# A change to a kernel

A Trainium2 kernel in Tile. Each change is traced through the code before it is run; then its result is given, and at the end why.

## The inputs

From the reference program:

~~~python
kernel_name = 'mk_xattn_seq_d1_seqx_r4_c0a098'
~~~

The reference program's inputs, by name, type and shape:

~~~text
x: float32 [2, 1024, 256]
ctx_768: float32 [2, 154, 192]
L0_xattn_ln1_g: float32 [256]
L0_xattn_ln1_b: float32 [256]
L0_xattn_ln2_g: float32 [256]
L0_xattn_ln2_b: float32 [256]
L0_xattn_ln3_g: float32 [256]
L0_xattn_ln3_b: float32 [256]
L0_xattn_sa_wq: float32 [256, 1024]
L0_xattn_sa_wk: float32 [256, 1024]
L0_xattn_sa_wv: float32 [256, 1024]
L0_xattn_sa_wo: float32 [1024, 256]
L0_xattn_sa_bo: float32 [256]
L0_xattn_ca_wq: float32 [256, 1024]
L0_xattn_ca_wk: float32 [192, 1024]
L0_xattn_ca_wv: float32 [192, 1024]
L0_xattn_ca_wo: float32 [1024, 256]
L0_xattn_ca_bo: float32 [256]
L0_xattn_ff_w1: float32 [256, 2048]
L0_xattn_ff_b1: float32 [2048]
L0_xattn_ff_w2: float32 [1024, 256]
L0_xattn_ff_b2: float32 [256]
~~~

## The kernel

This version passes the check below. Parts that the changes do not touch are left out, as marked.

~~~python
from contextlib import ExitStack
import concourse.bass as bass
import concourse.tile as tile
from concourse import mybir
from concourse.masks import make_identity
from concourse._compat import with_exitstack
F32 = mybir.dt.float32
AF = mybir.ActivationFunctionType
ALU = mybir.AluOpType
AX = mybir.AxisListType
P = 128
EPS = 1e-5
@with_exitstack
def tile_transformer_block(ctx: ExitStack, tc: tile.TileContext, a: dict, out: bass.AP):
# ... lines 15 to 17 left out
    B, S, D = x.shape
    T, DC = cond.shape[1:]
    DA = w["sa_wq"].shape[1]
    DF = w["ff_w2"].shape[0]
    DH = 64
    NPAIR = DA // (2 * DH)
    NQ = 4
    HP = NPAIR // NQ
    NT = S // P
    GT = 4
    NG = NT // GT
    NC = D // P
    HR = P // 2
    NH = D // HR
    CC = DC // 2
    KP = T // 2
    KB = 32
    NB = -(-T // KB)
    VC = 2 * P
    HB = 512
    QG = 2 * KB
    TP = NB * KB
    NM = P // QG
    QH = S // 2
    GH = QH // QG
    NK = HB // KB
    TG = HB // T
    NF = DF // P
    SH = GH // 2
# ... lines 47 to 49 left out
    const = ctx.enter_context(tc.tile_pool(name="const", bufs=1))
    one = ctx.enter_context(tc.tile_pool(name="one", bufs=1))
    wpool = ctx.enter_context(tc.tile_pool(name="w", bufs=1))
    p2 = ctx.enter_context(tc.tile_pool(name="p2", bufs=2))
    small = ctx.enter_context(tc.tile_pool(name="small", bufs=4))
    pt_ = ctx.enter_context(tc.tile_pool(name="pt", bufs=2))
    pp_ = ctx.enter_context(tc.tile_pool(name="pp", bufs=7))
    ps_m = ctx.enter_context(tc.tile_pool(name="ps_m", bufs=2, space=bass.MemoryType.PSUM))
    ps_o = ctx.enter_context(tc.tile_pool(name="ps_o", bufs=2, space=bass.MemoryType.PSUM))
    dram = ctx.enter_context(tc.tile_pool(name="dram", bufs=1, space=bass.MemoryType.DRAM))
    scored = ExitStack()
    ps_s = scored.enter_context(tc.tile_pool(name="ps_s", bufs=2, space=bass.MemoryType.PSUM))
    def mm_tile(name):
        return ps_m.tile([P, HB], F32, tag="mm", name=name)
    def sum_tile(name):
        return ps_o.tile([P, HB], F32, tag="po", name=name)
    xt = {
        (b, g): const.tile([P, GT, D], F32, tag=f"x{b}{g}", name=f"x{b}{g}")
        for b in range(B) for g in range(NG)
    }
    def load_x(queue, b, t):
        queue.dma_start(
            out=xt[b, t // GT][:, t % GT:t % GT + 2, :],
# ... lines 73 to 76 left out
    n_of = {n: w[n].shape[0] // (HR if n in twice else P) for n in names}
    n_rows = sum(n_of.values())
    cols = const.tile([P, n_rows], F32, tag="cols", name="cols")
# ... lines 80 to 86 left out
    rows = pp_.tile([n_rows - n_cols, P], F32, tag="P", name="rows")
    for t in range(0, NT // 2, 2):
        load_x(nc.sync, 0, t)
        load_x(nc.scalar, 0, NT // 2 + t)
    for n in names[:2]:
        for r0 in range(0, P, HR):
            (nc.scalar if n == names[0] else nc.sync).dma_start(
                out=cols[r0:r0 + HR, row_of[n]:row_of[n] + NH],
                in_=w[n].rearrange("(r p) -> p r", p=HR),
            )
    bias = {}
    def load_bias(n):
        bias[n] = one.tile([P, D], F32, tag="bias", name=n)
        nc.sync.dma_start(out=bias[n], in_=w[n].partition_broadcast(P))
    def load_rows(pool, tag, name, src, p, queue=nc.sync):
        c = src.shape[0] // p
        t = pool.tile([p, c, src.shape[1]], F32, tag=tag, name=name)
        queue.dma_start(out=t, in_=src.rearrange("(c p) f -> p c f", p=p))
        return t
    def load_slice(name, c0, n, p):
# ... lines 107 to 112 stand in the diff
            nc.sync.dma_start(out=t[r0:r0 + HR], in_=own.rearrange("(c p) f -> p c f", p=HR))
# ... lines 114 to 120 stand in the diff
    def load_ahead_parts():
        def tile_of_x(t):
            nc.sync.dma_start(
                out=xt[B - 1, t // GT][:, t % GT, :], in_=x[B - 1, t * P:(t + 1) * P, :])
        tiles = [lambda t=t: tile_of_x(t) for t in tile_order("sa")]
        slots = [u * 2 * SH + n for u in range(1, 3) for n in (0, 1, 4, 5)]
        return dict(zip(slots, tiles))
    def load_out(kind, b, g):
        t = wo[kind, b, g] = p2.tile([P, HP, D], F32, tag="wo", name=f"{kind}_wo{b}_{g}")
# ... lines 130 to 137 stand in the diff
        for f in range(0, P, p):
            nc.sync.dma_start(out=own[:, f:f + p], in_=w[n].rearrange("(r p) -> r p", p=p))
    cn = []
    for b in range(B):
        cn.append(pp_.tile([KP, 2, DC], F32, tag="P", name=f"cn{b}"))
        nc.sync.dma_start(out=cn[b], in_=cond[b].rearrange("(t p) d -> p t d", p=KP))
    load_bias("sa_bo")
    power = const.tile([P, 2], F32, tag="power", name="power")
    nc.gpsimd.memset(power, -0.5)
    ident = const.tile([P, P], F32, tag="ident", name="ident")
# ... lines 148 to 154 stand in the diff
    def turn_rows():
        pt = spare["bank"]("p_rows")
        nc.tensor.transpose(
            pt[:, :n_rows - n_cols], rows, ident[:n_rows - n_cols, :n_rows - n_cols]
        )
        return lambda: nc.scalar.copy(cols[:, n_cols:], pt[:, :n_rows - n_cols])
    def turn_context(b):
        pc = spare["bank"](f"pc{b}")
        for c in range(2):
            for i in range(2):
                nc.tensor.transpose(
                    pc[:CC, c * T + i * KP:c * T + (i + 1) * KP],
                    cn[b][:, i, c * CC:(c + 1) * CC], ident[:KP, :KP],
                )
        return lambda: nc.scalar.copy(
            ctxT[:, :, b * TP:b * TP + T], pc[:CC, :2 * T].rearrange("p (c k) -> p c k", c=2)
        )
    ends = const.tile([P, DA // 2], F32, tag="ends", name="ends")
    hT, vs, qk, oT = {}, {}, {}, {}
    spare = {"bank": mm_tile, "out": mm_tile, "turned": False}
    added = set()
    def norm_pieces(kind, b, first=False):
        ln = {"sa": "ln1", "ca": "ln2", "ff": "ln3"}[kind]
        g0, b0 = row_of[ln + "_g"], row_of[ln + "_b"]
        st = {}
        nh = NC if kind == "ff" else NH
# ... lines 181 to 188 stand in the diff
            nc.vector.bn_stats(s6, xt[b, order[t] // GT][:, order[t] % GT, :])
            nc.vector.bn_aggr(st["mv", t // 2 * 2][:, t % 2, :], s6)
        def deviation(t):
            mv = st["mv", t]
            var = small.tile([P, 2], F32, tag="var", name=f"var_{ln}_{b}_{t}")
            (nc.vector if first else nc.gpsimd).tensor_scalar(
                var, mv[:, :, 1], EPS, 1.0, op0=ALU.add, op1=ALU.mult
            )
            rstd = small.tile([P, 2], F32, tag="rstd", name=f"rstd_{ln}_{b}_{t}")
            nc.gpsimd.tensor_tensor(rstd, var, power, ALU.pow)
            st["rstd", t] = rstd
        def normalize(t):
            rstd = st["rstd", t]
            off = small.tile([P, 2], F32, tag="off", name=f"off_{ln}_{b}_{t}")
            nc.vector.scalar_tensor_tensor(
                off, st["mv", t][:, :, 0], -1.0, rstd, op0=ALU.mult, op1=ALU.mult
            )
            pool, tag = (one, "xn") if narrow(kind, b) and not first else (pp_, "P")
            xn = pool.tile([P, nh, 2, D // nh], F32, tag=tag, name=f"xn_{ln}_{b}_{t}")
            st["xn", t] = xn
            for i in range(2):
                xs = xt[b, order[t + i] // GT][:, order[t + i] % GT, :]
                xs, own = xs.rearrange("p (c d) -> p c d", c=nh), xn[:, :, i, :]
                if (kind, b) == ("ff", B - 1):
                    soon.append(lambda own=own, xs=xs, i=i: nc.scalar.activation(
                        own, xs, AF.Identity, bias=off[:, i:i + 1], scale=rstd[:, i:i + 1]))
                elif not narrow(kind, b) or first and i == 1:
# ... lines 216 to 220 left out
        def turn(t):
            n = 2 if first else 1
            bank = mm_tile if first and t == 2 else spare["bank"]
            ph = [bank(f"ph_{ln}_{b}_{t}_{i}") for i in range(n)]
            for i in range(2 * D // P):
                nc.tensor.transpose(
                    ph[i * n * P // (2 * D)][:, i % (2 * D // P // n) * P:][:, :P],
                    st["xn", t].rearrange("p c i d -> p (c i d)")[:, i * P:(i + 1) * P], ident)
            def store():
                k = NC * 2 * P // nh
                for c in range(nh):
                    own = st["hT"][:, c, t // 2 * k:(t // 2 + 1) * k]
                    turned = ph[c * n // nh][:, c % (nh // n) * k:][:, :k]
# ... lines 234 to 256 left out
        later.extend(lambda t=t: add(t) for t in range(NT))
        if b == B - 1 and kind != "ff":
            later.append(lambda: load_bias({"sa": "ca_bo", "ca": "ff_b2"}[kind]))
    def norm_beside(kind, b):
        after = {"sa": None, "ca": "sa", "ff": "ca"}[kind]
# ... lines 262 to 264 left out
        for fns, first in ((turn, 3), (stats, 0), (deviation, 1), (normalize, 2)):
            for i, fn in enumerate(fns):
                t = i if fns is stats else 2 * i + 1
                lag.setdefault(first + t // n, []).append((fn, fns is turn))
        for k in range(NT // n + 3):
            tiles = tile_order(kind)[k * n:(k + 1) * n]
            needs = [(after, b, half, t) for half in range(NQ) for t in tiles if after]
            def step(fns):
                done = [fn() for fn, _ in fns]
                return next((fn for fn in done if fn), None)
            parts = [lag[k]]
            if kind == "ca" and b == B - 1 or kind == "ff" and b < B - 1:
                parts = [[f for f in lag[k] if f[1] == turns] for turns in (True, False)]
            for fns in parts:
                if fns:
                    side.append(
                        (any(turns for _, turns in fns), needs, lambda fns=fns: step(fns)))
        if not narrow(kind, b):
            side.append((False, (), lambda: add_biases(kind, b)))
    def two_banks(name):
        return [mm_tile(f"{name}_{r}") for r in range(2)]
    def project_both(pq, wt, h, m, t0=0, n=S // 2, at=0):
        for c in range(NH):
            for f in range(0, P, m):
                for r in range(2):
                    own = slice(r * HR, (r + 1) * HR)
                    nc.tensor.matmul(
                        pq[r][f:f + m, at:at + n], lhsT=wt[own, c, f:f + m],
                        rhs=h[own, c, t0:t0 + n], start=(c == 0), stop=(c == NH - 1),
                        tile_position=(r * HR, f),
                    )
    def take_both(dst, pq, mul=None, t0=0, n=S // 2, shared=False):
        for r in range(2):
            k0, own = r * S // 2 + t0, pq[r][:, :n]
            if mul is not None:
                if shared and r:
                    nc.vector.tensor_scalar(
                        dst[:, k0:k0 + n], own, mul, 1.0, op0=ALU.mult, op1=ALU.mult)
                else:
                    nc.scalar.activation(dst[:, k0:k0 + n], own, AF.Copy, scale=mul)
                continue
            dk = dst.rearrange("p (h n j) -> p n h j", h=2, j=KB)[:, k0 // QG:(k0 + n) // QG]
            own = own.rearrange("p (n h j) -> p n h j", h=2, j=KB)
            if shared and r:
# ... lines 309 to 341 stand in the diff
    def self_unit(b, pr):
# ... lines 343 to 349 stand in the diff
        project_both(pq, wsl["sa", pr, "q"], hT["sa", b], m, t0, S // 2 - t0)
        return lambda: take_both(qk["sa", b, pr][0], pq, scale, t0, S // 2 - t0)
    def self_pieces(b, pr):
        def q():
# ... lines 354 to 371 stand in the diff
        for e in range(2):
            for i in range(HP):
                nc.tensor.matmul(
                    py[:, e * D:(e + 1) * D], lhsT=o[:, i, (t + e) * P:(t + e + 1) * P],
                    rhs=wo[kind, b, g][:, i, :], start=(i == 0), stop=(i == HP - 1),
                )
        xs = xt[b, t // GT][:, t % GT:t % GT + 2, :].rearrange("p t d -> p (t d)")
        def add():
# ... lines 380 to 383 left out
    def out_rounds(b, g, tiles):
        o = oT["sa", b, g]
        py = [bank(f"pr{b}_{g}_{t}") for bank, t in zip([sum_tile] * 2 + [mm_tile] * 2, tiles)]
        def cross(pair, swapped):
            for i in range(HP):
                for f in range(0, P, KB):
                    for r in (1, 0):
                        at = 2 * pair + (r ^ swapped)
                        own, t0 = slice(r * HR, (r + 1) * HR), tiles[at] * P + f
                        nc.tensor.matmul(
                            py[at][f:f + KB, :D], lhsT=o[own, i, t0:t0 + KB],
                            rhs=wo["sa", b, g][own, i, :],
                            start=swapped == 0 and i == 0, stop=swapped == 1 and i == HP - 1,
                            tile_position=(r * HR, f), skip_group_check=True)
        def second(pair):
            seen = small.tile([1, 1], F32, tag="seen", name=f"seen{b}_{g}_{tiles[2 * pair]}", bufs=1)
            nc.scalar.copy(seen, py[2 * pair][:1, :1])
            cross(pair, 1)
        def add(at):
            t = tiles[at]
            xs = xt[b, t // GT][:, t % GT, :]
            nc.vector.tensor_tensor(xs, py[at][:, :D], xs, ALU.add)
            added.add(("sa", b, g, t))
        for pair in range(2):
            cross(pair, 0)
        return [lambda pair=pair: second(pair) for pair in range(2)], [
            lambda at=at: add(at) for at in range(4)]
    def out_order(kind):
        return [t for t in tile_order("ff" if kind == "ca" else "ca") if t % 2 == 0]
    def scores(u, q, k, g):
        sc = ps_s.tile([P, 2, HB], F32, tag="s", name=f"s_{u}")
        for a4 in range(4):
            a2, h = divmod(a4, 2)
            for j in range(2):
                r = slice(j * DH, (j + 1) * DH)
                c = g * QG + a2 * KB
                nc.tensor.matmul(
                    sc[a4 * KB:(a4 + 1) * KB, j, :], lhsT=q[r, c:c + KB],
                    rhs=k[r, h * HB:(h + 1) * HB], start=True, stop=True,
                    tile_position=(j * DH, a4 * KB),
# ... lines 424 to 427 left out
    def exponents(u, sc, st, i, between=()):
        pr = pp_.tile([P, 2, HB], F32, tag="P", name=f"p_{u}")
# ... lines 430 to 437 left out
    def exchange(st, last=False):
# ... lines 439 to 449 left out
    def denominators(u, st, dd):
# ... lines 451 to 453 left out
        nc.gpsimd.tensor_tensor(zz, ee, st[:, :, 1].rearrange("p s i j -> p s (i j)"), ALU.mult)
# ... lines 455 to 457 left out
    def weigh(po, v, pT, t):
        for e in range(2):
            for a2 in range(2):
                r = slice(a2 * QG, (a2 + 1) * QG)
                n = 2 * t + (e ^ a2)
                for d in range(0, 2 * DH, KB):
                    nc.tensor.matmul(
                        po[a2][d:d + KB, :QH // 2],
                        lhsT=v[r, t, e, d:d + KB], rhs=pT[r, d // DH * NK + n, :],
                        start=(t == 0 and e == 0), stop=(t == NT - 1 and e == 1),
                        tile_position=(a2 * QG, d),
                    )
    work, outs = [], []
    side, lates = [], []
    stores, adds = [], []
    later, soon = [], []
    def run(piece):
        done = piece()
        if done is not None:
            (adds if getattr(done, "adds", False) else stores).append(done)
    def flush(queue):
        for fn in queue:
            fn()
        queue.clear()
    def run_work(n, n_side, bank=None, n_sum=0):
        while n > 0 and work:
            n -= work[0].banks
            run(work.pop(0))
        for _ in range(min(n_side, len(side))):
            needs_bank, needs, fn = side[0]
            if needs_bank and not bank and n <= 0 or not added.issuperset(needs):
                break
            if needs_bank and not bank:
                n -= 1
            spare["bank"] = bank or mm_tile
            run(fn)
            side.pop(0)
        for i in range(min(max(n, 0) + n_sum, len(outs))):
            spare["out"] = mm_tile if i < n else sum_tile
            run(outs.pop(0))
    def out_pieces(kind, b, half, tiles):
# ... lines 499 to 504 stand in the diff
        v = slot[p]
        v["rd"] = small.tile([P, 4], F32, tag="rd", name=f"rd_{p}")
        nc.vector.reciprocal(v["rd"], v["den"])
    def weighted(p, i, js=(0, 1)):
        v = slot[p]
        pr = v["members"][i]
        for j in js:
# ... lines 512 to 522 left out
        pr = v["members"][i]
# ... lines 524 to 526 left out
    def turn_group(p, i):
        if p < 0:
            return
        h, g = divmod(p, SH)
        if g == 0 and i == 0:
            halves[h] = pt_.tile([P, 2 * NK, QH // 2], F32, tag="pT", name=f"pT_{h}")
        c = (2 * g + i) * KB
        nc.vector.transpose(
            halves[h][:, :, c:c + KB],
# ... lines 536 to 539 left out
    def softmax_steps(p):
        before, older = slot.get(p - 1), slot.get(p - 2)
# ... lines 542 to 544 left out
        if before:
            before["dd"] = differences(p - 1, before["st"])
    def softmax_join(p):
        if p in slot:
            v = slot[p]
            v["ee"], v["den"] = denominators(p, v["st"], v["dd"])
    def self_values(h, part):
        b, pr = units[h // 2]
        if part == 0:
            halves[h, "po"] = [sum_tile(f"po_{h}_{a2}") for a2 in range(2)]
            if pr % HP == 0 and h % 2 == 0:
# ... lines 556 to 562 stand in the diff
        def store():
            for a2 in range(2):
                nc.scalar.copy(
                    dst.rearrange("p (g a i) -> p g a i", a=2, i=KB)[:, :, a2, :],
                    po[a2][:, :QH // 2].rearrange("p (g i) -> p g i", i=KB),
                )
        return store
# ... lines 570 to 576 stand in the diff
        if p >= 2:
            reciprocals(p - 2)
        maxima(sc[1], st, 1)
        def then(between, taken):
            members = [exponents(f"{p}_0", sc[0], st, 0, between[:1])]
            for fn in between[1:]:
                fn()
            softmax_steps(p)
            members.append(exponents(f"{p}_1", sc[1], st, 1))
# ... lines 586 to 588 left out
            exchange(st, p == SA - 1)
            slot[p] = {"st": st, "members": members}
            turn_group(p - 3, 1)
            for fn in taken:
                fn()
            if p >= 2:
                turn_group(p - 2, 0)
        return then
    held, kept, rounds = [], [], []
# ... lines 598 to 631 stand in the diff
    CG = [(t, min(TG, NT - t)) for t in range(0, NT, TG)]
    CA = len(CG) * NU
    crossed, pTc = {}, {}
    def cross_queries(b, pr, m=P, bank=mm_tile, tag="QT"):
        q = qk["ca", b, pr] = p2.tile([P, S], F32, tag=tag, name=f"q_ca{b}_{pr}")
        pq = [bank(f"pq_ca{b}_{pr}_{r}") for r in range(2)]
        project_both(pq, wsl["ca", pr, "q"], hT["ca", b], m)
        return lambda: take_both(q, pq, scale)
    def load_keys(pr, n):
        t = load_rows(wpool, "ck", f"ca_wk_{pr}", w["ca_wk"][:, pr * P:(pr + n) * P], CC)
        for i in range(n):
            wsl["ca", pr + i, "k"] = t[:, :, i * P:(i + 1) * P]
    def context_keys(pr, bank):
        pk = bank(f"pk_{pr}")
        for c in range(2):
            nc.tensor.matmul(
# ... lines 648 to 654 stand in the diff
        for c in range(2):
            nc.sync.dma_start(out=t[:, c], in_=own[:, c])
        wsl["ends"] = t
    vd = {
        (b, pr): dram.tile([TP, VC], F32, name=f"vd{b}_{pr}")
        for b in range(B) for pr in range(0, NPAIR, 2)
    }
    def context_ends():
        pe = mm_tile("pe")
        for c in range(2):
            for b in range(B):
                for half in range(2):
                    r0 = (2 * b + half) * KB
                    nc.tensor.matmul(
                        pe[r0:r0 + KB, :], lhsT=ctxT[:, c, (b + 1) * TP - KB:(b + 1) * TP],
                        rhs=wsl["ends"][:, c, half, :], start=(c == 0), stop=(c == 1),
                        tile_position=(0, r0),
                    )
        def keep(b, pr):
            half, c0 = divmod(pr * P, DA // 2)
            last = (2 * b + half) * KB
            nc.sync.dma_start(out=vd[b, pr][P:, :], in_=ends[last:last + KB, c0:c0 + VC])
        def store():
            nc.scalar.copy(ends, pe)
            later.extend(
                lambda b=b, pr=pr: [keep(b, pr), keep(b, pr + 2)]
                for b in range(B) for pr in range(0, NPAIR, 4))
        return store
    def context_values(b, pr, bank=mm_tile):
        v = vs["ca", b, pr // 2] = pt_.tile([P, NB, VC], F32, tag="V", name=f"v_ca{b}_{pr}")
        pv = bank(f"pv_ca{b}_{pr}")
        for c in range(2):
            nc.tensor.matmul(
                pv[:, :VC], lhsT=ctxT[:, c, b * TP:b * TP + P],
                rhs=wsl["ca", pr, "v"][:, c, :], start=(c == 0), stop=(c == 1),
            )
        def store():
            own = one.tile([P, VC], F32, tag="own_v", name=f"own_v{b}_{pr}")
            nc.scalar.copy(own, pv[:, :VC])
            later.insert(0, lambda: nc.sync.dma_start(out=vd[b, pr][:P, :], in_=own))
# ... lines 695 to 699 left out
            later.insert(2, lambda: back(0))
            later.insert(3, lambda: back(2))
        return store
    def cross_pieces(b, pr):
        return [
            costing(2, lambda: cross_queries(b, pr, KB)),
            costing(2, lambda: cross_queries(*units[1], KB, tag="KT")),
        ]
    def cross_first(c):
# ... lines 709 to 715 stand in the diff
                r = slice(j * DH, (j + 1) * DH)
                nc.tensor.matmul(
                    sc[:, j, i * T:(i + 1) * T], lhsT=q[r, (t0 + i) * P:(t0 + i + 1) * P],
                    rhs=k[r, :], start=True, stop=True,
                )
        neg = small.tile([P, 2, 4], F32, tag="zz", name=f"neg_{c}")
        nc.vector.tensor_reduce(
            neg[:, :, :nt], sc[:, :, :nt * T].rearrange("p j (i k) -> p j i k", k=T), AX.X, ALU.max,
            negate=True,
        )
        def then(between=None):
            pr_ = pp_.tile([P, 2, TG, NB * KB], F32, tag="P", name=f"p_{c}")
            nc.gpsimd.memset(pr_[:, :, :, T:], 0.0)
            den = small.tile([P, 2, TG], F32, tag="den", name=f"den_{c}")
            for j in range(2):
                if j and between:
                    between()
                for i in range(nt):
                    nc.scalar.activation(
                        pr_[:, j, i, :T], sc[:, j, i * T:(i + 1) * T], AF.Exp,
                        bias=neg[:, j, i:i + 1], accum_out=den[:, j, i:i + 1],
                    )
            def late():
                rden = small.tile([P, 2, TG], F32, tag="rden", name=f"rden_{c}")
                nc.vector.reciprocal(rden[:, :, :nt], den[:, :, :nt])
                for j in range(2):
                    for i in range(nt):
                        nc.gpsimd.tensor_scalar(
                            pr_[:, j, i, :T], pr_[:, j, i, :T], rden[:, j, i:i + 1], 1.0,
# ... lines 745 to 749 left out
    def cross_turn(c):
        ui, n = divmod(c, len(CG))
        t0, nt = CG[n]
        pr_ = crossed.pop(c)
        for j in range(2):
            nc.vector.transpose(
                pTc["ring"][:, ui % 3, :, j, t0 * KB:(t0 + nt) * KB].rearrange(
# ... lines 757 to 759 left out
    def cross_values(ui, banks):
        b, pr = units[ui]
        v, v0 = vs["ca", b, pr // 2], pr % 2 * P
        if pr % HP == 0:
            oT["ca", b, pr // HP] = pt_.tile([P, HP, S], F32, tag="oT", name=f"o_ca{b}_{pr}")
        po = [bank(f"poc_{ui}_{a4}") for a4, bank in enumerate(banks)]
# ... lines 766 to 792 left out
    NPR = B * 2
    BT = S // 4
    FU = NPR * NF
    wsum, wh, ub, psum, pools = {}, {}, {}, {}, {}
    def hold_gated():
# ... lines 798 to 809 left out
        parts = [
# ... lines 811 to 813 left out
        parts.extend(lambda f=f: part2(f) for f in range(0, NF, 2))
        return w1, w2, parts
    def part_tile(name):
        return pools["f"].tile([P, HB], F32, tag="f", name=name)
    def weight_sums(n):
        if n == 0:
            for i in (1, 2):
                wsum[i] = p2.tile([P, DF], F32, tag="KT", name=f"w1s{i}")
        if n == DF // (2 * P):
            wsum[4] = p2.tile([P, DF], F32, tag="QT", name="w1s4")
        f = n * 2 * P % DF
        own = slice(f, f + 2 * P)
        (g0, a0), (g1, a1) = ([w1[:, c, h, own] for h in (1, 0)] for c in range(NC))
# ... lines 827 to 835 left out
    def token_sums(pair):
        b, t0 = divmod(pair * 2 * BT, S)
        h = hT["ff", b]
        own = [[h[:, c, t0 + j * BT:t0 + (j + 1) * BT] for j in range(2)] for c in range(NC)]
        t = pp_.tile([P, 3, BT], F32, tag="P", name=f"hs{pair}")
# ... lines 841 to 848 left out
    def product(n, i, into, first):
        pair, f = divmod(n, NF)
        own = slice(f * P, (f + 1) * P)
        lhs = {
            1: w1[:, 0, 1, own], 2: w1[:, 1, 1, own], 3: wsum[4][:, own], 4: w1[:, 1, 0, own],
            5: wsum[1][:, own], 6: wsum[2][:, own], 7: w1[:, 0, 0, own],
        }[i]
        nc.tensor.matmul(
            into[:, :BT], lhsT=lhs, rhs=wh[pair][i], start=first, stop=True,
            skip_group_check=True)
    def gate_first(n):
        pair, f = divmod(n, NF)
# ... lines 861 to 868 stand in the diff
        own = pp_.tile([P, 4, BT], F32, tag="P", name=f"own{n}")
        pa = mm_tile(f"pa{n}")
        psum[n] = (pa, part_tile(f"pb{n}"), part_tile(f"pc{n}"), own)
        product(n, 1, pa, True)
        nc.scalar.copy(own[:, 0, :], pa[:, :BT])
        if n:
            gate_last(n - 1)
        product(n, 6, psum[n][1], True)
        nc.vector.tensor_tensor(own[:, 1, :], psum[n][1][:, :BT], own[:, 0, :], ALU.add)
        product(n, 5, psum[n][2], True)
        nc.vector.tensor_tensor(own[:, 2, :], psum[n][2][:, :BT], own[:, 0, :], ALU.add)
    def biases(n):
        c = row_of["ff_b1"] + n % NF
        return cols[:, c:c + 1], cols[:, c + NF:c + NF + 1]
    def gate_second(n):
        pair, f = divmod(n, NF)
        pa, pb, pc, own = psum[n]
        ba, bg = biases(n)
        product(n, 2, pa, False)
        nc.scalar.activation(own[:, 3, :], pa[:, :BT], AF.Gelu, bias=bg)
        product(n, 7, pb, False)
        nc.vector.scalar_tensor_tensor(
            own[:, 2, :], pb[:, :BT], ba, own[:, 2, :], op0=ALU.add, op1=ALU.add)
        product(n, 3, pc, False)
        nc.vector.tensor_tensor(own[:, 1, :], pc[:, :BT], own[:, 1, :], ALU.add)
        nc.scalar.activation(own[:, 1, :], own[:, 1, :], AF.Gelu, bias=bg)
        nc.gpsimd.tensor_tensor(ub[pair][1][:, f, :], own[:, 2, :], own[:, 1, :], ALU.mult)
    def gate_last(n):
        pair, f = divmod(n, NF)
        pa, pb, pc, own = psum.pop(n)
        product(n, 4, pb, False)
        nc.vector.scalar_tensor_tensor(
            own[:, 0, :], pb[:, :BT], biases(n)[0], own[:, 0, :], op0=ALU.add, op1=ALU.add)
        nc.gpsimd.tensor_tensor(ub[pair][0][:, f, :], own[:, 0, :], own[:, 3, :], ALU.mult)
        if f == NF - 1:
            early, late = (1, 4, 2), (5, 6, 3, 7)
            if pair == NPR - 1:
                sums.extend((pair, i, m) for m in early for i in range(TF))
                sums.extend((pair, i, m) for i in range(TF) for m in late)
            else:
                sums.extend((pair, i, m) for i in range(TF) for m in early + late)
    sums, summed = [], {}
    half = {}
    def hold_sums():
        wx = pt_.tile([P, 2 * NK, QH // 2], F32, tag="pT", name="wx").rearrange("p a b -> p (a b)")
        n2 = NF // 2 * BT
        half["t"] = {
            i: wpool.tile([P, NF // 2, P], F32, tag=tag, name=f"w2s{i}", bufs=2 if tag == "wq" else 1)
# ... lines 917 to 943 left out
    def partial(pair, i, m):
        if m == 1:
            bank = mm_tile if pair == NPR - 1 and i else sum_tile
            summed[pair, i] = [bank(f"pf{pair}_{i}_{r}") for r in range(2)]
        into, own = summed[pair, i]
        at = {2: 0, 3: 1, 4: 2, 5: 3}.get(m)
# ... lines 950 to 985 left out
    with tc.manual_schedule():
        stats, deviation, normalize, turn = norm_pieces("sa", 0, True)
        spare["bank"] = sum_tile
        def emit(*pieces):
            for piece in pieces:
                run(piece)
            flush(stores)
        self_unit(*units[0])
        own = [ps_s.tile([P, 2, HB], F32, tag="s", name=f"first_{r}") for r in range(2)]
        banks = {"q": [own[r][:, 0, :] for r in range(2)], "k": [own[r][:, 1, :] for r in range(2)]}
        def part(what, i):
            at = banks[what] if i < 2 else banks["k2"]
            project_both(at, wsl["sa", 0, what], hT["sa", 0], P, i * P, P, i % 2 * P)
        def take(what, i):
            at = banks[what] if i < 2 else banks["k2"]
            take_both(qk["sa", 0, 0]["qk".index(what)], at, scale if what == "q" else None,
                      i * P, 2 * P, shared=True)
        for _ in range(27):
# ... lines 1004 to 1008 left out
        part("q", 0)
        part("k", 0)
# ... lines 1011 to 1014 left out
        part("q", 1)
        emit(normalize[3])
        copies()
        part("k", 1)
        copies = turn[3]()
        banks["k2"] = two_banks("first_k")
        part("k", 2)
# ... lines 1022 to 1024 left out
        part("k", 3)
        take("k", 2)
        load_keys(0, 3)
        ahead = load_ahead_parts()
        ahead[0] = lambda: load_weights("sa", units[1][1], "k")
        ahead[1] = lambda: load_weights("sa", units[1][1], "q")
        side.append((True, (), lambda: together(*(lambda b=b: turn_context(b) for b in range(B)))))
        side.append((True, (), lambda: context_keys(0, sum_tile)))
        side.append((True, (), lambda: together(*(
# ... lines 1034 to 1040 stand in the diff
            if p in (3 * SH, 2 * SH * (NPAIR + 1) + SH):
                norm_beside("sa" if p == 3 * SH else "ca", int(p == 3 * SH))
            if p == SA - SH:
                work.extend(held)
                held.clear()
            ui, n = divmod(p, 2 * SH)
# ... lines 1047 to 1053 stand in the diff
                adds.pop(0)()
            adds.extend(taken[2:])
            flush(kept)
            if later and (p < 4 or n in (2, 4, 6) and p < SA - 2):
                later.pop(0)()
            if p in ahead:
# ... lines 1060 to 1084 stand in the diff
        for c in range(CA):
            if c == 0:
                pTc["ring"] = pt_.tile(
                    [P, 2 * NK, QH // 2], F32, tag="pT", name="pT_ca"
                ).rearrange("p a b -> p (a b)")[:, :3 * 2 * NB * NT * KB].rearrange(
                    "p (u n j q) -> p u n j q", u=3, n=NB, j=2)
            if c == SH:
                out_pieces("sa", B - 1, NQ - 1, out_order("sa"))
                w1, w2, parts = hold_gated()
                add_biases("ca", 0)
                others = later[:] + [lambda: None] * (len(parts) - len(later))
                later[:] = [fn for pair in zip(parts, others) for fn in pair] + others[len(parts):]
            ui, n = divmod(c, len(CG))
            nxt = units[ui + 1] if ui + 1 < NU else None
            if n == 0:
                cross_beside(ui)
            elif n == 1 and 1 <= ui < NU - 2:
                load_weights("ca", units[ui + 2][1], "q")
            elif n == 2 and nxt and ui:
                load_weights("ca", nxt[1], "v")
            flush(adds)
            between = None
            if c < 2:
                if c == 0:
                    turn_group(SA - 3, 1)
                reciprocals(SA + c - 2)
                factors(SA + c - 2)
            then = cross_first(c)
            if c < 2:
                weighted(SA + c - 2, 0)
                weighted_beside(SA + c - 2, 1)
                if c == 0:
                    slot[SA - 1]["dd"] = differences(SA - 1, slot[SA - 1]["st"])
                    between = lambda: softmax_join(SA - 1)
            flush(stores)
            flush(lates)
            if n == 0 and ui > 1:
                own, between = cross_values(ui - 2, [mm_tile] * 2 + [sum_tile] * 2)
                lates.append(then(between))
                own()
            else:
                lates.append(then(between))
            if c < 2:
                turn_group(SA + c - 2, 0)
                turn_group(SA + c - 2, 1)
# ... lines 1130 to 1171 left out
        pools["f"] = ctx.enter_context(
            tc.tile_pool(name="ps_f", bufs=4, space=bass.MemoryType.PSUM))
        flush(adds)
        for k in range(2 * FU):
# ... lines 1176 to 1208 left out
            pair, at = divmod(k - 5, 2 * NF)
# ... lines 1210 to 1243 left out
~~~

## The check

Each version is built for the chip and then run in the instruction-level simulator with its race detector on. The run must end, and the outputs must be finite and agree with the reference within bounds. A version can fail by a data race, a semaphore race, a deadlock, NaN or inf, wrong values, a read of memory that it has not written, or a refusal by the build. The simulator fills memory that was never written with NaN and refuses most reads of bytes that still belong to an earlier tile. Tile gives a tile its slot at its first write; tiles of one tag take their slots in the order in which the code first writes them, while other ready work may be reordered; a deadlock over slots is found when the kernel is built.

## Change 1, to the kernel above

~~~diff
--- before.py
+++ after.py
@@ -107,6 +107,14 @@
         own = w[name][:, c0:c0 + n]
         if p != HR:
             return load_rows(wpool, name[3:], f"{name}_{c0}", own, p)
+        if n == VC:
+            t = wpool.tile([P, NH, n], F32, tag=name[3:], name=f"{name}_{c0}")
+            own = own.rearrange("(c p) f -> p c f", p=HR)
+            return t, [
+                lambda r0=r0, c=c: nc.sync.dma_start(
+                    out=t[r0:r0 + HR, c:c + 2, :], in_=own[:, c:c + 2, :])
+                for c in range(0, NH, 2) for r0 in range(0, P, HR)
+            ]
         t = wpool.tile(
             [P, NH, n], F32, tag=name[3:], name=f"{name}_{c0}", bufs=2 if name[3:] == "wq" else 1)
         for r0 in range(0, P, HR):
@@ -114,7 +122,10 @@
         return t
     wsl, wo = {}, {}
     def load_weights(kind, pr, what):
-        if kind == "sa" or what == "q":
+        if kind == "sa" and what == "v":
+            wsl[kind, pr, what], parts = load_slice(f"{kind}_w{what}", pr * P, VC, HR)
+            return parts
+        elif kind == "sa" or what == "q":
             wsl[kind, pr, what] = load_slice(f"{kind}_w{what}", pr * P, P, HR)
         elif pr % 2 == 0:
             wsl[kind, pr, what] = load_slice(f"{kind}_w{what}", pr * P, VC, CC)
@@ -130,8 +141,10 @@
         c0 = g * HP * P
         nc.sync.dma_start(
             out=t, in_=w[f"{kind}_wo"][c0:c0 + HP * P, :].rearrange("(i p) d -> p i d", p=P))
-    for what in "qkv":
+    for what in "qk":
         load_weights("sa", 0, what)
+    for part in load_weights("sa", 0, "v"):
+        part()
     for n in names[2:]:
         own = rows[row_of[n] - n_cols:row_of[n] - n_cols + n_of[n], :]
         p = HR if n in twice else P
@@ -148,7 +161,16 @@
     make_identity(nc, ident)
     ctxT = const.tile([CC, 2, B * TP], F32, tag="ctxT", name="ctxT")
     nc.gpsimd.memset(ctxT, 0.0)
-    kT = const.tile([P, NPAIR, B * TP], F32, tag="kT", name="kT")
+    third_v = const.tile([P, NT, 2, P], F32, tag="third_v", name="third_v")
+    NKD = NPAIR - 2
+    flat_v = third_v.rearrange("p t e d -> p (t e d)")
+    homes = [p2.tile([P, NC * S], F32, tag="hT", name=f"home{b}") for b in range(B)]
+    kd = dram.tile([P, NKD, B * TP], F32, name="kd")
+    def by_key(flat):
+        return flat[:, :NKD * B * TP].rearrange("p (r n) -> p r n", r=NKD)
+    staged, kept_keys, late_keys = by_key(homes[B - 1]), by_key(flat_v), {}
+    def key_home(pr):
+        return kept_keys[:, pr, :] if pr < NKD else late_keys[pr]
     def together(*pieces):
         dones = [piece() for piece in pieces]
         return lambda: [done() for done in dones]
@@ -181,8 +203,7 @@
         order = tile_order(kind)
         def stats(t):
             if t == 0:
-                st["hT"] = hT[kind, b] = p2.tile(
-                    [P, nh, NC * S // nh], F32, tag="hT", name=f"hT_{ln}_{b}")
+                st["hT"] = hT[kind, b] = homes[b].rearrange("p (c n) -> p c n", c=nh)
             if t % 2 == 0:
                 st["mv", t] = small.tile([P, 2, 2], F32, tag="mv", name=f"mv_{ln}_{b}_{t}")
             s6 = small.tile([P, 6], F32, tag="st", name=f"st_{ln}_{b}_{t}")
@@ -309,33 +330,35 @@
                 nc.vector.tensor_copy(dk, own)
             else:
                 nc.scalar.copy(dk, own)
-    def project_self_values(v, pv, wt, h, i0, n, soon):
-        for i in range(i0, i0 + n):
+    def project_self_values(v, pv, wt, h, i0):
+        for i in range(2):
             for c in range(NH):
-                for r in range(2):
-                    own = slice(r * HR, (r + 1) * HR)
-                    nc.tensor.matmul(
-                        pv[r][:, i * P:(i + 1) * P], lhsT=h[own, c, i * P:(i + 1) * P],
-                        rhs=wt[own, c, :], start=(c == 0), stop=(c == NH - 1),
-                        tile_position=(r * HR, 0),
-                    )
+                for f in range(0, P, KB):
+                    for r in range(2):
+                        own, t0 = slice(r * HR, (r + 1) * HR), (i0 + i) * P + f
+                        nc.tensor.matmul(
+                            pv[r][f:f + KB, i * VC:(i + 1) * VC], lhsT=h[own, c, t0:t0 + KB],
+                            rhs=wt[own, c, :], start=(c == 0), stop=(c == NH - 1),
+                            tile_position=(r * HR, f),
+                        )
         def store():
-            tiles = [slice(r * GT + i0, r * GT + i0 + n) for r in range(2)]
             for r in range(2):
-                nc.scalar.copy(
-                    v[:, tiles[r], 0, :],
-                    pv[r][:, i0 * P:(i0 + n) * P].rearrange("p (t d) -> p t d", d=P))
-            if i0 + n == GT:
-                move()
-        def other_half():
-            nc.sync.dma_start(out=v[:QG, :, 1, :], in_=v[QG:, :, 0, :])
-            nc.sync.dma_start(out=v[QG:, :, 1, :], in_=v[:QG, :, 0, :])
-        def move():
-            if soon:
-                other_half()
-            else:
-                later.append(other_half)
+                for e in range(2):
+                    t0 = r * GT + i0
+                    nc.scalar.copy(
+                        v[e][:, t0:t0 + 2, 0, :],
+                        pv[r].rearrange("p (t e d) -> p t e d", t=2, e=2)[:, :, e, :])
+            if i0 + 2 == GT:
+                for move in half_moves(v[0]):
+                    move()
+                moves.extend(half_moves(v[1]))
         return store
+    def half_moves(v):
+        return [
+            lambda: nc.sync.dma_start(out=v[:QG, :, 1, :], in_=v[QG:, :, 0, :]),
+            lambda: nc.sync.dma_start(out=v[QG:, :, 1, :], in_=v[:QG, :, 0, :]),
+        ]
+    moves, values_of = [], {}
     def costing(n, fn):
         fn.banks = n
         return fn
@@ -343,7 +366,6 @@
         qk["sa", b, pr] = (
             p2.tile([P, S], F32, tag="QT", name=f"q_sa{b}_{pr}"),
             p2.tile([P, S], F32, tag="KT", name=f"k_sa{b}_{pr}"),
-            pt_.tile([P, NT, 2, P], F32, tag="V", name=f"v_sa{b}_{pr}"),
         )
     def self_queries(b, pr, m=KB, t0=0):
         pq = two_banks(f"pq_sa{b}_{pr}")
@@ -354,18 +376,21 @@
             self_unit(b, pr)
             return self_queries(b, pr)
         def k():
-            pk = [sum_tile(f"pk_sa{b}_{pr}_{r}") for r in range(2)]
+            pk = two_banks(f"pk_sa{b}_{pr}")
             project_both(pk, wsl["sa", pr, "k"], hT["sa", b], KB)
             return lambda: take_both(qk["sa", b, pr][1], pk)
-        return [costing(2, q), costing(2, k)] + value_pieces(b, pr, 1)
-    def value_pieces(b, pr, parts, soon=True):
-        n = GT // parts
-        return [
-            costing(2, lambda i=i: project_self_values(
-                qk["sa", b, pr][2], two_banks(f"pv_sa{b}_{pr}_{i}"), wsl["sa", pr, "v"],
-                hT["sa", b], i * n, n, soon))
-            for i in range(parts)
-        ]
+        return [costing(2, q), costing(2, k)]
+    def value_pieces(u, bank):
+        (b, pr), n = units[u], GT // 2
+        def piece(i0):
+            if i0 == 0:
+                for e in range(2):
+                    values_of[u + e] = third_v if u + e in in_third else pt_.tile(
+                        [P, NT, 2, P], F32, tag="V", name=f"v_sa{u + e}")
+            return project_self_values(
+                [values_of[u + e] for e in range(2)],
+                [bank(f"pv_sa{u}_{i0}_{r}") for r in range(2)], wsl["sa", pr, "v"], hT["sa", b], i0)
+        return [costing(2, lambda i0=i0: piece(i0)) for i0 in range(0, GT, n)]
     def out_piece(kind, b, g, t):
         o = oT[kind, b, g]
         py = spare["out"](f"py_{kind}{b}_{g}_{t}")
@@ -499,6 +524,7 @@
         outs.extend(lambda t=t: out_piece(kind, b, half, t) for t in tiles)
     units = [(b, pr) for b in range(B) for pr in range(NPAIR)]
     NU = len(units)
+    in_third = (3, 6, 9, 13)
     SA = 2 * SH * NU
     slot, halves = {}, {}
     def reciprocals(p):
@@ -556,7 +582,7 @@
                 oT["sa", b, pr // HP] = pt_.tile([P, HP, S], F32, tag="oT", name=f"o_sa{b}_{pr}")
         po = halves[h, "po"]
         for t in range(NT // 2 * part, NT // 2 * (part + 1)):
-            weigh(po, qk["sa", b, pr][2], halves[h], t)
+            weigh(po, values_of[h // 2], halves[h], t)
         if part == 0:
             return None
         dst = oT["sa", b, pr // HP][:, pr % HP, (h % 2) * QH:(h % 2 + 1) * QH]
@@ -570,7 +596,7 @@
     def self_first(p):
         b, pr = units[p // (2 * SH)]
         g = p % (2 * SH)
-        q, k, _ = qk["sa", b, pr]
+        q, k = qk["sa", b, pr]
         st = small.tile([P, 2, 2, 2, 2], F32, tag="st8", name=f"st_{p}")
         sc = [scores(f"{p}_{i}", q, k, 2 * g + i) for i in range(2)]
         maxima(sc[0], st, 0)
@@ -598,34 +624,53 @@
     def self_beside(ui):
         nxt = self_pieces(*units[ui + 1]) if ui + 1 < NU else cross_pieces(*units[0])
         if ui + 1 < NU:
+            if ui % 2:
+                nxt = [fn for pair in zip(nxt, value_pieces(ui + 1, sum_tile)) for fn in pair]
             work.extend(nxt)
         else:
             work.extend(nxt[:1])
             held.extend(nxt[1:])
-        if ui >= HP:
-            ob, og = divmod((ui - HP) // HP, NQ)
-            t0 = (ui % HP) * 2
-            rounds.append((ob, og, [t + e for t in out_order("sa")[t0:t0 + 2] for e in range(2)]))
+        if ui >= HP and ui % HP == 0:
+            ob, og = divmod(ui // HP - 1, NQ)
+            for t0 in range(0, NG * 2, 2):
+                rounds.append(
+                    (ob, og, [t + e for t in out_order("sa")[t0:t0 + 2] for e in range(2)]))
         if ui in (4, 6):
             add_biases("sa", (ui - 4) // 2)
+    coming = []
+    to_dram = [(2, 5), (2, 7), (3, 0), (3, 1), (3, 3), (3, 5)]
+    from_dram = [(NU - 2, n) for n in (1, 2, 5, 6, 7)] + [(NU - 1, 0)]
     def load_ahead(p):
         ui, n = divmod(p, 2 * SH)
-        for what in "qkv":
-            at = {"q": 2, "k": 3, "v": 2 * SH - 1}[what] + 3 * (ui == 0 and what != "v")
-            if n != at or ui + 2 >= NU and what == "k":
+        for what in "qk":
+            if n != (2 if what == "q" and ui else 2 * SH - 2 - (what == "q")):
                 continue
             if ui + 2 < NU:
                 load_weights("sa", units[ui + 2][1], what)
-            elif ui + 2 == NU or what == "q":
+            elif what == "q":
                 load_weights("ca", units[ui + 2 - NU][1], what)
+        if n == 0 and 0 < ui < NU - 2 and ui % 2 == 0:
+            coming.extend(load_weights("sa", units[ui + 2][1], "v"))
+        for _ in range(min(2, len(coming))):
+            coming.pop(0)()
+        if moves and ui % 2 == 0 and n in (3, 4):
+            moves.pop(0)()
+        if n == 2 * SH - 1 and ui + 2 == NU:
+            load_weights("ca", units[0][1], "v")
+        if (ui, n) in to_dram:
+            i = to_dram.index((ui, n))
+            nc.sync.dma_start(out=kd[:, i, :], in_=staged[:, i, :])
+        if (ui, n) in from_dram:
+            i = from_dram.index((ui, n))
+            nc.sync.dma_start(out=kept_keys[:, i, :], in_=kd[:, i, :])
         if p == SA - SH:
             load_weights("ca", units[2][1], "q")
-        if n == 2 * SH - 2 and ui % HP == 1 and p < SA - 2:
+        if n == SH and ui % HP == 1 and p < SA - SH:
             k = ui // HP
             load_out("sa", *divmod(k, NQ))
         if p == 3:
             load_keys(3, 3)
-        if p == SH + 1:
+        if p == SH:
             load_ends()
         if p == SA - SH - 6:
             load_keys(6, 2)
@@ -648,7 +693,11 @@
                 pk[:, :B * TP], lhsT=wsl["ca", pr, "k"][:, c, :], rhs=ctxT[:, c, :],
                 start=(c == 0), stop=(c == 1),
             )
-        return lambda: nc.scalar.copy(kT[:, pr, :], pk[:, :B * TP])
+        return lambda: nc.scalar.copy(
+            staged[:, pr, :] if pr < NKD else late_keys[pr], pk[:, :B * TP])
+    def hold_late_keys():
+        late_keys[NKD] = one.tile([P, B * TP], F32, tag="xn", name="k_6")
+        late_keys[NKD + 1] = wpool.tile([P, B * TP], F32, tag="wk", name="k_7")
     def load_ends():
         t = pt_.tile([CC, 2, 2, DA // 2], F32, tag="oT", name="ca_wv_ends")
         own = w["ca_wv"].rearrange("(c p) (h f) -> p c h f", p=CC, h=2)
@@ -709,7 +758,7 @@
         ui, n = divmod(c, len(CG))
         b, pr = units[ui]
         t0, nt = CG[n]
-        q, k = qk["ca", b, pr], kT[:, pr, b * TP:b * TP + T]
+        q, k = qk["ca", b, pr], key_home(pr)[:, b * TP:b * TP + T]
         sc = ps_s.tile([P, 2, HB], F32, tag="s", name=f"sc_{c}")
         for i in range(nt):
             for j in range(2):
@@ -861,8 +910,7 @@
         if f == 0:
             one_u = pt_.tile([P, NF, BT], F32, tag="oT" if pair % 2 else "V", name=f"u{pair}_0")
             if pair == 0:
-                other = kT.rearrange("p a b -> p (a b)")[:, :NF * BT].rearrange(
-                    "p (f t) -> p f t", f=NF)
+                other = flat_v[:, :NF * BT].rearrange("p (f t) -> p f t", f=NF)
             else:
                 other = pt_.tile([P, NF, BT], F32, tag="oT" if pair % 2 else "V", name=f"u{pair}_1")
             ub[pair] = (one_u, other)
@@ -1034,7 +1082,7 @@
             lambda pr=pr: context_keys(pr, sum_tile) for pr in (1, 2)))))
         side.append((True, (), turn_rows))
         work.append(costing(2, lambda: self_queries(*units[0], P, 2 * P)))
-        work.extend(value_pieces(*units[0], 2, False))
+        work.extend(value_pieces(0, mm_tile))
         for p in range(SA):
             if p % (2 * SH) == 0:
                 self_beside(p // (2 * SH))
@@ -1047,7 +1095,7 @@
             then = self_first(p)
             flush(stores)
             between, taken = (), ()
-            if rounds and n == (2 if ui == NU - 1 else 2 * SH - 2):
+            if rounds and n in (2, 2 * SH - 2):
                 between, taken = out_rounds(*rounds.pop(0))
             then(between, taken[:2])
             if adds:
@@ -1060,25 +1108,26 @@
                 ahead[p]()
             load_ahead(p)
             if p < 2 * SH - 1 or p % SH in (1, 2):
-                run_work(2 if p < SA - SH else 1, n == SH + 1 or p < SH, sum_tile)
+                if not between:
+                    run_work(2 if p < SA - SH else 1, n == SH + 1 or p < SH, sum_tile)
                 if n == SH + 1:
                     stores.reverse()
                 if p == LAG:
-                    load_weights("sa", units[1][1], "v")
-                if p == 3 * SH + 2:
+                    coming.extend(load_weights("sa", units[2][1], "v"))
+                if p == SH + 1:
+                    for pr in (3, 4):
+                        run(lambda: context_keys(pr, mm_tile))
+                elif p == SH + 2:
+                    run(lambda: context_keys(5, mm_tile))
                     run(context_ends)
-                elif p == SH + 2:
-                    run(lambda: together(*(
-                        lambda pr=pr: context_keys(pr, sum_tile) for pr in (3, 4))))
-                    flush(stores)
+                elif p == SA - SH - 2:
+                    hold_late_keys()
+                    for pr in range(NKD, NPAIR):
+                        run(lambda: context_keys(pr, mm_tile))
                 elif p == SA - 2:
                     run(lambda: context_values(*units[0]))
-                    for pr in (6, 7):
-                        run(lambda: context_keys(pr, sum_tile))
                     flush(stores)
             else:
-                if p == SH + 3:
-                    kept.append(context_keys(5, mm_tile))
                 run(lambda: self_values(p // SH - 1 - (p % SH == 0), int(p % SH == 0)))
                 if n == SH - 1:
                     run_work(0, 1)
~~~

### Trace

1. Hunks, in order.
   - `load_slice` gains an `n == VC` branch: tag "wv", [P, NH, 256], filled by parts. `load_weights` returns those parts.
   - `kT` is replaced by `third_v`, `homes` (tag "hT"), DRAM `kd`, `staged`, `kept_keys` and `late_keys`.
   - `hT` becomes a view of `homes[b]`.
   - `project_self_values` makes two units' values, 32 columns at a time. `half_moves` and `moves` are added.
   - `self_unit` drops V. Keys go to `two_banks`. `value_pieces(u, bank)` creates two value tiles.
   - `in_third`, `values_of` and the two-part `qk` are new.
   - `self_beside` interleaves value pieces and appends two rounds on even units.
   - `load_ahead` gets new timings and the DRAM trips of the keys.
   - Late keys take slots "xn" and "wk". `key_home` replaces the reads of `kT`.
   - `other` is taken from `flat_v`. The loop pops rounds at n = 2 and 6 and runs context keys at new steps.

2. Sizes. The keys' `h * HB` with h < 2 and `S // 2` columns per bank give S = 1024. Hence NT = 8, QH = 512, GH = 8, SH = 4 and 8 steps per unit. Two tiles of D columns per bank give D = 256, NC = 2, NH = 4. NPAIR = 8, as keys 6 and 7 are the last; NQ = 4, so HP = 2. With B = 2, NU = 16 and SA = 128. `vd[...][P:, :]` has KB rows, so TP = 160 and B * TP = 320.

3. Space. `kT` took 8 * 320 * 4 = 10240 bytes per partition; `third_v` takes 8 * 2 * 128 * 4 = 8192. The "wv" slot grows from 2048 to 4096. These balance. The six staged keys need 1920 floats of 2048, which fits both `homes` and `flat_v`. Late keys need 1280 bytes in 2048-byte slots. No overflow arises here.

4. Projection. Does `pv[r][f:f + KB, i * VC:(i + 1) * VC]` break the accumulation bits? The last trip (i = 1) writes columns 256 to 511, within one bank. Rows r = 0 and r = 1 write different banks, and the four f are four quadrants. The Trainium skill's PSUM page says that a first matmul clears bits per bank and quadrant. Group i = 0 has finished its four c before i = 1 starts in that quadrant, so no open sum is lost. The store splits 512 as t = 2, e = 2, d = 128, matching the layout.

5. Who reads values, and when? For p >= 7 with p % 4 in (0, 3), the loop calls `self_values(p // SH - 1 - (p % SH == 0), int(p % SH == 0))`.
   - p = 7: h = 0, part 0. p = 8: h = 0, part 1.
   - p = 11: h = 1, part 0. p = 12: h = 1, part 1.

   `weigh(po, values_of[h // 2], ...)` with h = 1 reads `values_of[0]`. So the last reads of unit 0's values are emitted at p = 11 and p = 12.

6. When are the next values written? In unit 0, `work` holds the late queries, two value pieces, then q and k of unit 1: five items of two banks. Each of p = 0 to 4 runs one, since `n -= work[0].banks` takes 2 from 2. The list is empty before unit 1. At ui = 1, `zip(nxt, value_pieces(ui + 1, sum_tile))` gives q, v0, k, v1. The `run_work` steps are n = 1, 2, 5, 6, and no round exists yet. So q runs at p = 9 and v0 at p = 10. The store of v0 is flushed at p = 11, right after `self_first(p)` and ahead of `self_values(1, 0)`.

7. Does v0 have a home? `pt_` has two slots and the "V" tiles give no `bufs`. `v_sa0` and `v_sa1` hold both. Unit 2 is not in `(3, 6, 9, 13)`, so `v_sa2` is a third "V" tile. Its first write is the `nc.scalar.copy` into `v[e]` with e = 0. It needs the slot of `v_sa0`, which is released only after the reads of h = 1. Unit 1's own values are read later still, so slot 1 cannot serve sooner.

8. Could those reads run first, with the copy merely waiting? `self_values(1, 0)` creates `halves[h, "po"] = [sum_tile(...) for a2 in range(2)]`. Tag "po" has two slots. v0's `pv_sa2_0_0` and `pv_sa2_0_1` are also `sum_tile`s, first written by the projection at p = 10, ahead of `po_1_0` and `po_1_1`. One tag is written in code order, so h = 1 needs both pv banks back. They come back only when the copies of v0 have read them.
   - Copy of pv into `v_sa2`: waits for the slot of `v_sa0`.
   - Slot of `v_sa0`: waits for the `weigh` matmuls of h = 1.
   - Those matmuls: wait for the "po" slots held by pv.
   - Release of pv: waits for the copy.

   This ring closes through slots alone, whatever the order of other ready work.

9. Could side work or omitted loop lines shift v0 past p = 12? Side pieces use `bank=sum_tile` and do not reduce n ahead of `work`, which is drained first. The diff prints the `run_work` call, and v0 is second in its list. Omitted lines show nothing that is needed to form the ring.

10. Remaining places. `rounds` pops at n = 2. At p = 18 it takes the first two of `out_order("sa")`. `norm_pieces` pairs `order[t]` and `order[t + 1]` on the two partition halves, which `take_both` sends to tokens 0 and 512 onward, so the even tiles are 0, 4, 2, 6 and the round is tiles 0, 1, 4, 5. Unit 1's second half of `oT` (h = 3) is computed at p = 19 and 20. Tiles 4 and 5 of i = 1 are therefore read before their write: a second fault, at run time.

11. `third_v` has a similar clash: v0 for unit 9 is stored at p = 59, while unit 6 (h = 13) reads its values at p = 59 and 60. Tiles 0, 1, 4 and 5 would hold the wrong unit's data. That is a third fault, of values.

12. Weighing. The slot ring of step 8 is met on every schedule, and the build finds it before any instruction runs. The unwritten read at p = 18 and the overwritten values at p = 59 would come only afterwards. The forecast is a deadlock over the "V" and "po" slots, reported when the kernel is built.

Verdict before the run: it deadlocks (chance of passing: 4 in 100).

### Result

The version deadlocked.

~~~text
DeadlockException: Deadlock detected!
Tile v_sa2_1328 (needed by I-1418, InstTensorCopy from kernel.py::348) is waiting for a slot of tag 'V' of pool 'pt' (bufs=2); all of that tag's slots are held by v_sa0_443, v_sa1_444.
Tile po_1_0_1447 (needed by I-1449, InstMatmult from kernel.py::489) is waiting for a slot of tag 'po' of pool 'ps_o' (bufs=2); all of that tag's slots are held by pv_sa2_0_0_1329, pv_sa2_0_1_1330.
If the tiles on a line above must be live at the same time, raise bufs= for their tag or give some of them another tag.
  line 1289, in kernel: with tile.TileContext(nc) as tc:
~~~

## Trying a fix

Step 8 holds: `v_sa2_1328` at I-1418 needs the "V" slot of `v_sa0_443`, while `po_1_0_1447` at I-1449 needs the banks of `pv_sa2_0_0_1329` and `pv_sa2_0_1_1330`. Values must follow p = 12. Steps 10 and 11, and `from_dram` at unit 14, slip likewise.

~~~diff
--- before.py
+++ after.py
@@ -626,5 +626,5 @@
         if ui + 1 < NU:
             if ui % 2:
-                nxt = [fn for pair in zip(nxt, value_pieces(ui + 1, sum_tile)) for fn in pair]
+                nxt = nxt + value_pieces(ui + 1, sum_tile)
             work.extend(nxt)
         else:
@@ -640,5 +640,5 @@
     coming = []
     to_dram = [(2, 5), (2, 7), (3, 0), (3, 1), (3, 3), (3, 5)]
-    from_dram = [(NU - 2, n) for n in (1, 2, 5, 6, 7)] + [(NU - 1, 0)]
+    from_dram = [(NU - 2, n) for n in (5, 6, 7)] + [(NU - 1, n) for n in (0, 1, 3)]
     def load_ahead(p):
         ui, n = divmod(p, 2 * SH)
@@ -650,5 +650,5 @@
             elif what == "q":
                 load_weights("ca", units[ui + 2 - NU][1], what)
-        if n == 0 and 0 < ui < NU - 2 and ui % 2 == 0:
+        if n == 2 and 0 < ui < NU - 2 and ui % 2 == 0:
             coming.extend(load_weights("sa", units[ui + 2][1], "v"))
         for _ in range(min(2, len(coming))):
@@ -1096,5 +1096,5 @@
             flush(stores)
             between, taken = (), ()
-            if rounds and n in (2, 2 * SH - 2):
+            if rounds and n == (2 if ui % 2 else 2 * SH - 2):
                 between, taken = out_rounds(*rounds.pop(0))
             then(between, taken[:2])
@@ -1124,5 +1124,5 @@
                     hold_late_keys()
                     for pr in range(NKD, NPAIR):
-                        run(lambda: context_keys(pr, mm_tile))
+                        run(lambda: context_keys(pr, sum_tile))
                 elif p == SA - 2:
                     run(lambda: context_values(*units[0]))
~~~

Value pieces now run at p = 13 and 14, later at n = 6 and the next n = 1, after the reads at n = 4. Rounds pop at even n = 6 and odd n = 2, after unit `2g + 1` is stored. The round at p = 122 holds both "mm" banks, so the late keys take "po". Weights for v load from n = 2, and keys return from p = 117. No space is added. Left-out norm timing and a later hidden fault are the main risks. Chance of passing: 72 in 100.

The patched version passed the check.

The run confirms that the five edits together pass; no edit was tested alone, so the new times for rounds, weights, keys and late-key banks are not proven one by one, and nothing was run on a chip. The patch cures the ring by ordering. It gives up the interleaving of value pieces with queries and keys, and the overlap of v0 with the previous values. No further place to mend shows.

## Why change 1 failed

The rule that decides it, from the message and the stated check: a tile takes its slot at its first write, in code order within a tag, and gives it back after its last use. The starting kernel was safe because from unit 2 on each unit's values followed q and k, at n = 5 of the unit before, after the old values' last read, and used `two_banks`, outside the tag of the weighing sums.

On a chip. The build stops while the instructions are being ordered, so no program exists and nothing reaches a chip.

The trace in hindsight. The forecast was right, and steps 6 to 8 decided it. Step 11 overstates: "Tiles 0, 1, 4 and 5 would hold the wrong unit's data"; the store at p = 59 writes only `[:, t0:t0 + 2, 0, :]`, so the index-1 half would still be unit 6's. The clash itself stands by the code, not run; in the patched version that v0 comes at p = 62 and its copies at p = 63, after p = 60. Step 10's early read is also not run, and it infers the left-out `tile_order` from the half layout. The patched version pops its first round at p = 22, after h = 3 is stored. The trace misses one more clash over `third_v`: `from_dram` returns keys into `third_v` at n = 1 and 2 of unit 14, before unit 13's values are read there at n = 3. The results settle none of the three.

To carry over. When work that fills a tile is moved ahead of the last read of the tile whose slot it needs, check whether, until it has written there, it holds slots of another tag for which that read must itself wait. Here the tile was `v_sa2` and the other tag was "po".
